# A change to a kernel

A Trainium2 kernel in raw Bass. Each change is traced through the code before it is run; then its result is given, and at the end why.

## The inputs

From the reference program:

~~~python
kernel_name = 'mk_hybrid_d1_jaxref_r8_39ab5f'
~~~

The reference program's inputs, by name, type and shape:

~~~text
L0_attn_a_content: float32 [4, 1024, 128]
L0_attn_a_Wq: float32 [128, 128]
L0_attn_a_Wk: float32 [128, 128]
L0_attn_a_Wv: float32 [128, 128]
L0_attn_b_w_qkv: float32 [384, 128]
L0_attn_b_w_out: float32 [128, 128]
L0_attn_b_b_out: float32 [128]
L0_ffn_router_w: float32 [128, 8]
L0_ffn_expert_bias: float32 [8]
L0_ffn_w1: float32 [8, 128, 128]
L0_ffn_w2: float32 [8, 128, 128]
L0_ffn_w3: float32 [8, 128, 128]
L0_ffn_sw1: float32 [128, 128]
L0_ffn_sw2: float32 [128, 128]
L0_ffn_sw3: float32 [128, 128]
~~~

## The kernel

This version passes the check below. Parts that the changes do not touch are left out, as marked.

~~~python
from contextlib import ExitStack
import numpy as np
import concourse.bass as bass
from concourse import mybir
F32 = mybir.dt.float32
BF16 = mybir.dt.bfloat16
F32R = mybir.dt.float32r
ALU = mybir.AluOpType
ACT = mybir.ActivationFunctionType
AX = mybir.AxisListType
P = 128
B = 4
S = 1024
D = 128
HD = 8
NG = 4
GH = 4
GR = GH * HD
NT = S // P
TILES = B * NT
CHUNK = 512
CT = CHUNK // P
CHUNKS = B * S // CHUNK
HALVES = S // CHUNK
E = 8
NE = E + 1
PRODUCTS = 3
ROWS = PRODUCTS * HD
MAXROW = ROWS
TILE_ROWS = 32
LIMBS = 2
SLOTS = 4
HEADS = NG * GH
EPS = 1e-5
SCALE = float(HD) ** -0.5
DMA = 16
class Buffers:
    pass
def allocate(nc, ctx):
    m = Buffers()
    def sb(name, shape, dt=F32):
        return ctx.enter_context(nc.sbuf_tensor(name, shape, dt))
    m.x = sb("x", [P, TILES * D])
    m.attn = sb("attn", [P, TILES * D])
    m.ident = sb("ident", [P, P])
# ... lines 46 to 63 left out
    m.expo = sb("expo", [P, CT])
    m.qx = sb("qx", [P, SLOTS, S], F32R)
    m.kx = sb("kx", [P, SLOTS, S], F32R)
    m.vg = sb("vg", [P, TILES, HEADS, HD + 1])
    m.causal = sb("causal", [P, P])
    m.w01 = sb("w01", [P, HD + 1])
    m.ps_one = ctx.enter_context(nc.psum_tensor("ps_one", [P, 2, CHUNK], F32))
    m.ps_two = ctx.enter_context(nc.psum_tensor("ps_two", [P, 2, 2 * CHUNK], F32))
    m.ps_sum = ctx.enter_context(nc.psum_tensor("ps_sum", [P, 2, CHUNK], F32))
    m.qk_rows = nc.dram_tensor("qk_rows", (B, 2, PRODUCTS, P, S), F32R, kind="Internal").ap()
    m.passed_dve, m.passed_pool = (ctx.enter_context(nc.semaphore(name)) for name in ("passed_dve", "passed_pool"))
    return m
def tile_cols(tile):
    return bass.ds(tile * D, D)
def chunk_cols(chunk):
    return bass.ds(chunk * CHUNK, CHUNK)
def hold(eng, sem, value, passed):
    eng.wait_ge(sem, value)
    eng.sem_inc(passed, 1)
def over_chunks(eng, body, lead=0, start=0):
    for t in range(-lead, CHUNKS):
        body(t, t, lambda k: 0 <= t + k < CHUNKS)
def moment_semaphores(nc, ctx, tag):
    def sem(name):
        return ctx.enter_context(nc.semaphore(f"{tag}_{name}"))
    s = Buffers()
    s.moments = sem("moments")
    s.stats_done = sem("stats_done")
    s.stats_kept = sem("stats_kept")
    s.shifted = sem("shifted")
    s.rstd_done = sem("rstd_done")
    return s
def moments(dve, m, s, chunk, h):
    tile_sums(dve, m, s, chunk, h)
    tile_moments(dve, m, s, chunk, h)
def tile_sums(dve, m, s, chunk, h):
    hold(dve, s.rstd_done, chunk + 1, m.passed_dve)
    for t in range(CT):
        dve.bn_stats(m.stats[:, h, t, :], m.x[:, tile_cols(chunk * CT + t)]).then_inc(s.moments, 1)
def tile_moments(dve, m, s, chunk, h):
    hold(dve, s.moments, chunk * CT + CT, m.passed_dve)
    for t in range(CT):
        dve.bn_aggr(m.mv[:, h, t, :], m.stats[:, h, t, :]).then_inc(s.stats_done, 1)
    hold(dve, s.stats_done, chunk * CT + CT, m.passed_dve)
    dve.tensor_copy(m.mean[:, bass.ds(chunk * CT, CT)], m.mv[:, h, :, 0]).then_inc(s.stats_kept, 1)
def deviations(pool, m, s, chunk, h):
    hold(pool, s.stats_kept, chunk + 1, m.passed_pool)
    pool.tensor_scalar(m.shifted[:, h, :], m.mv[:, h, :, 1], EPS, 0.0, ALU.add, ALU.add).then_inc(s.shifted, 1)
    hold(pool, s.shifted, chunk + 1, m.passed_pool)
    pool.tensor_tensor(m.rstd[:, bass.ds(chunk * CT, CT)], m.shifted[:, h, :], m.expo[:, :],
                       ALU.pow).then_inc(s.rstd_done, 1)
def setup(nc, m, a):
    with ExitStack() as ctx:
        x_loaded = [ctx.enter_context(nc.semaphore(f"x_loaded{b}")) for b in range(B)]
        loaded = ctx.enter_context(nc.semaphore("loaded"))
        cleared = ctx.enter_context(nc.semaphore("cleared"))
# ... lines 120 to 127 left out
        def _(sp):
            for b in range(B):
                sp.dma_start(m.x[:, b * NT * D:(b + 1) * NT * D].rearrange("p (t d) -> p t d", d=D),
                             a["x"][b, :, :].rearrange("(t p) d -> p t d", p=P)).then_inc(x_loaded[b], DMA)
            for out, src in loads:
                sp.dma_start(out, src).then_inc(loaded, DMA)
            sp.wait_ge(loaded, DMA * len(loads))
        @block.gpsimd
        def _(pool):
            pool.memset(m.ident[:, :], 0.0).then_inc(cleared, 1)
            pool.memset(m.w01[:, :], 0.0).then_inc(cleared, 1)
            pool.memset(m.causal[:, :], 1.0).then_inc(cleared, 1)
            pool.memset(m.expo[:, :], -0.5)
            pool.memset(m.vg[:, :, :, HD:HD + 1], 1.0)
            pool.memset(m.gates[:, :, E:NE], 1.0)
            pool.wait_ge(cleared, 3)
            pool.affine_select(out=m.causal[:, :], in_=m.causal[:, :], compare_op=ALU.is_ge, fill=0.0,
                               base=0, pattern=[[1, P]], channel_multiplier=-1)
            pool.affine_select(out=m.ident[:, :], in_=m.ident[:, :], compare_op=ALU.not_equal, fill=1.0,
                               base=0, pattern=[[-1, P]], channel_multiplier=1)
            pool.memset(m.w01[:, HD:HD + 1], 1.0)
            pool.memset(m.kx[:, :, :].bitcast(F32), 1.0)
            pool.sem_inc(s.rstd_done, 2)
            for chunk in range(CHUNKS):
                deviations(pool, m, s, chunk, chunk % 2)
        @block.vector
        def _(dve):
            for chunk in range(CHUNKS):
                dve.wait_ge(x_loaded[chunk // HALVES], DMA)
                moments(dve, m, s, chunk, chunk % 2)
def norm_semaphores(nc, ctx, tag):
    def sem(name):
        return ctx.enter_context(nc.semaphore(f"{tag}_{name}"))
    s = Buffers()
    s.xn_done = sem("xn_done")
    s.turned = sem("turned")
    s.xt_done = sem("xt_done")
    return s
def norm_dve_apply(dve, m, s, chunk, low):
    if low >= 2:
        dve.wait_ge(s.turned, chunk - 1)
    for t in range(CT):
        tile = chunk * CT + t
        dve.tensor_scalar(m.xn[:, low % 2, t * P:(t + 1) * P], m.x[:, tile_cols(tile)],
                          m.mean[:, bass.ds(tile, 1)], m.rstd[:, bass.ds(tile, 1)],
                          ALU.subtract, ALU.mult).then_inc(s.xn_done, 1)
def norm_pe_turn(pe, m, s, chunk, low):
    h = low % 2
    pe.wait_ge(s.xn_done, chunk * CT + CT)
    if low >= 2:
        pe.wait_ge(s.xt_done, chunk - 1)
    for t in range(CT):
        last = pe.transpose(m.ps_one[:, h, t * P:(t + 1) * P], m.xn[:, h, t * P:(t + 1) * P], m.ident[:, :])
    last.then_inc(s.turned, 1)
LOADS = 2 * GH
def project(nc, m, layer, later):
    rope = layer == "b"
    with ExitStack() as ctx:
        def sem(name):
            return ctx.enter_context(nc.semaphore(f"{layer}p_{name}"))
        def sb(name, shape, dt=F32):
            return ctx.enter_context(nc.sbuf_tensor(f"{layer}p_{name}", shape, dt))
# ... lines 190 to 197 left out
        low_done = sem("low_done")
        stored = [sem(f"stored{slot}") for slot in range(SLOTS)]
        limbs = sb("limbs", [P, SLOTS, LIMBS, 2 * CHUNK], F32R)
        prod_c = sb("prod_c", [P, 2, 2 * CHUNK])
        prod_s = sb("prod_s", [P, 2 * CHUNK])[:, :]
        USES = 2 if rope else 1
        def source(h):
            return prod_c[:, h, :] if rope else m.ps_two[:, h, :]
        block = ctx.enter_context(nc.Block())
        @block.sync
        def _(sp):
            for out, src in later:
                sp.dma_start(out, src).then_inc(later_loaded, DMA)
            for chunk in range(CHUNKS):
                b, h = divmod(chunk, HALVES)
                slot = chunk % SLOTS
                for limb, limb_done in ((0, high), (1, low_done)):
                    sp.wait_ge(limb_done, chunk + 1)
                    for c, order in enumerate(((0, 0, 1), (0, 1, 0))):
                        for row in range(PRODUCTS):
                            if order[row] == limb:
                                sp.dma_start(m.qk_rows[b, c, row, :, h * CHUNK:(h + 1) * CHUNK].bitcast(F32),
                                             limbs[:, slot, limb, c * CHUNK:(c + 1) * CHUNK].bitcast(F32)
                                             ).then_inc(stored[slot], DMA)
            for slot in range(SLOTS):
                sp.wait_ge(stored[slot], DMA * 2 * PRODUCTS * (CHUNKS // SLOTS))
            if later:
                sp.wait_ge(later_loaded, DMA * len(later))
        @block.gpsimd
        def _(pool):
            if rope:
                for chunk in range(CHUNKS):
                    pool.wait_ge(product, chunk * 2 + 2)
                    pool.tensor_tensor(prod_c[:, chunk % 2, :], prod_c[:, chunk % 2, :], prod_s, ALU.add
                                       ).then_inc(rotated, 1)
        @block.vector
        def _(dve):
            def body(t, low, has):
                if has(3):
                    norm_dve_apply(dve, m, s, t + 3, low + 3)
                if rope and has(1):
                    chunk, h = t + 1, (t + 1) % 2
                    if chunk >= 2:
                        dve.wait_ge(low_done, chunk - 1)
                    for n in range(2):
                        if n and chunk >= 1:
                            dve.wait_ge(rotated, chunk)
                        dve.wait_ge(qk_done, chunk * 2 + n + 1)
                        table = m.rope[:, n, h * CHUNK:(h + 1) * CHUNK].unsqueeze(1).to_broadcast([P, 2, CHUNK])
                        dve.tensor_tensor((prod_s if n else prod_c[:, h, :]).rearrange("p (i n) -> p i n", i=2),
                                          m.ps_two[:, n, :].rearrange("p (i n) -> p i n", i=2), table,
                                          ALU.mult).then_inc(product, 1)
                if has(0):
                    dve.wait_ge(high, t + 1)
                    dve.tensor_tensor(limbs[:, t % SLOTS, 1, :], source(t % 2), limbs[:, t % SLOTS, 0, :].bitcast(F32),
                                      ALU.subtract).then_inc(low_done, 1)
            over_chunks(dve, body, lead=3)
        @block.scalar
        def _(act):
            def body(t, low, has):
                if has(3):
                    h = (t + 3) % 2
                    act.wait_ge(s.turned, t + 4)
                    act.activation(m.xt[:, h, :], m.ps_one[:, h, :], ACT.Copy).then_inc(s.xt_done, 1)
                if has(1):
                    chunk, h = t + 1, (t + 1) % 2
                    if chunk >= SLOTS:
                        act.wait_ge(stored[chunk % SLOTS], DMA * 2 * PRODUCTS * (chunk // SLOTS))
                    if rope:
                        act.wait_ge(rotated, chunk + 1)
                    else:
                        act.wait_ge(qk_done, chunk + 1)
                    act.activation(limbs[:, chunk % SLOTS, 0, :], source(h), ACT.Copy).then_inc(high, 1)
                    act.wait_ge(v_done, chunk + 1)
                    act.activation(m.vg[:, chunk * CT:(chunk + 1) * CT, :, 0:HD],
                                   m.ps_sum[:, h, :].rearrange("p (t h d) -> p t h d", t=CT, h=HEADS),
                                   ACT.Copy).then_inc(v_copied, 1)
            over_chunks(act, body, lead=3)
        @block.tensor
        def _(pe):
            def body(t, low, has):
                if has(1):
                    norm_pe_turn(pe, m, s, t + 1, low + 1)
                if has(0):
                    h = t % 2
                    pe.wait_ge(s.xt_done, t + 1)
                    for n in range(USES):
                        slot = n if rope else h
                        if rope and t >= 1:
                            pe.wait_ge(product, t * 2 + n - 1)
                        if not rope and t >= 2:
                            pe.wait_ge(low_done, t - 1)
                        for i in range(2):
                            last = pe.matmul(m.ps_two[:, slot, i * CHUNK:(i + 1) * CHUNK],
                                             m.w_q[:, i, n, :], m.xt[:, h, :], start=True, stop=True)
                        last.then_inc(qk_done, 1)
                    if t >= 2:
                        pe.wait_ge(v_copied, t - 1)
                    for k in range(CT):
                        last = pe.matmul(m.ps_sum[:, h, k * D:(k + 1) * D], m.xt[:, h, k * P:(k + 1) * P],
                                         m.w_v[:, :], start=True, stop=True, skip_group_check=True)
                    last.then_inc(v_done, 1)
            over_chunks(pe, body, lead=1)
UNITS = NT * HALVES * 2
EXPS = HALVES * NT * GH
BLOCKS = HALVES * NT
GROUPS = B * NG
LEAD = 12
SUMS_AT = 6
PROB_SLOTS = 4
E_BANKS = 3
def heads_of(unit):
    pair = unit % 2
    return 2 * pair, 2 * pair + 1
def tile_half_of(unit):
    return divmod(unit // 2, HALVES)
def ring_uses():
    uses = {}
    total = GROUPS * UNITS
    for unit in range(total):
        uses.setdefault(max(unit - UNITS - LEAD, -1), []).append(("scores", unit))
        if unit % UNITS == 1 and unit >= UNITS:
            uses[max(unit - UNITS - LEAD, -1)].append(("maxima", unit // UNITS - 1))
    uses.setdefault(total - UNITS - LEAD + 1, []).append(("maxima", GROUPS - 1))
    for n in range(GROUPS - 1):
        uses.setdefault((n + 1) * UNITS + SUMS_AT, []).append(("sums", n))
    uses.setdefault(GROUPS * UNITS, []).append(("sums", GROUPS - 1))
    count = 0
    out = {}
    for step in sorted(uses):
        out[step] = []
        for kind, which in uses[step]:
            out[step].append((kind, which, count))
            count += 1
    return out
def attend(nc, m, layer):
    masked_after = layer == "a"
    uses = ring_uses()
    maxima_use = {which: count for at in uses.values() for kind, which, count in at if kind == "maxima"}
    with ExitStack() as ctx:
        def sem(name):
            return ctx.enter_context(nc.semaphore(f"{layer}t_{name}"))
        def sb(name, shape, dt=F32):
            return ctx.enter_context(nc.sbuf_tensor(f"{layer}t_{name}", shape, dt))
        group_loaded = [sem(f"group_loaded{slot}") for slot in range(SLOTS)]
        filled = sem("filled")
        taken = sem("taken")
        combined = sem("combined")
        split = sem("split")
        max_loaded = sem("max_loaded")
        e_filled = sem("e_filled")
        exp_done = sem("exp_done")
        masked = sem("masked")
        pv_done = sem("pv_done")
        acc_copied = sem("acc_copied")
        o_step = sem("o_step")
        mom = moment_semaphores(nc, ctx, f"{layer}tm") if masked_after else None
        negmax = sb("negmax", [P, 2, HALVES, GH * NT])
        lowest = sb("lowest", [P, GH * NT])
        turned_max = sb("turned_max", [GH * NT, P])
        mlimbs = sb("mlimbs", [GH * NT, LIMBS, P], F32R)
        probs = sb("probs", [P, PROB_SLOTS, GH, CHUNK])
        pdiag = sb("pdiag", [P, 2, GH, P])
        sums = sb("sums", [P, S])
        recip = sb("recip", [P, NT, GH, 1])
        heads = sb("heads", [P, NT, GH, HD])
        e_banks = (m.ps_one[:, 0, :], m.ps_one[:, 1, :], m.ps_sum[:, 1, :])
        acc = m.ps_sum[:, 0, :]
        block = ctx.enter_context(nc.Block())
        def pieces_of(j, half):
            lo, hi, edge = half * CHUNK, (half + 1) * CHUNK, (j + 1) * P
            if not masked_after or edge <= lo:
                return [("all", lo, hi)]
            if edge > hi:
                return [("ones", lo, hi)]
            return [("ones", lo, edge)] + ([("all", edge, hi)] if edge < hi else []) + [("diagonal", j * P, edge)]
        def diagonal(blk):
            return masked_after and blk % BLOCKS % NT // CT == blk % BLOCKS // NT
        def diagonals(blk):
            return sum(diagonal(k) for k in range(blk))
        @block.sync
        def _(sp):
            def load_group(n):
                b, g = divmod(n, NG)
                if n >= SLOTS:
                    sp.wait_ge(e_filled, EXPS * (n - SLOTS + 1))
                for c, dst in enumerate((m.qx, m.kx)):
                    for h in range(GH):
                        first = (g * GH + h) * HD
                        sp.dma_start(dst[TILE_ROWS * h:TILE_ROWS * h + ROWS, n % SLOTS, :].bitcast(F32),
                                     m.qk_rows[b, c, :, first:first + HD, :].bitcast(F32)).then_inc(group_loaded[n % SLOTS], DMA)
            def load_maxima(n):
                for limb in range(LIMBS):
                    sp.wait_ge(split, LIMBS * n + limb + 1)
                    for h in range(GH):
                        row = TILE_ROWS * h + MAXROW + limb
                        sp.dma_start(m.qx[row:row + 1, n % SLOTS, :].bitcast(F32).rearrange("p (t q) -> p t q", q=P),
                                     mlimbs[h * NT:(h + 1) * NT, limb, :].bitcast(F32)).then_inc(max_loaded, DMA)
            for n in range(3):
                load_group(n)
            load_maxima(0)
            for n in range(GROUPS):
                if n + 3 < GROUPS:
                    load_group(n + 3)
                if n + 1 < GROUPS:
                    load_maxima(n + 1)
        @block.gpsimd
        def _(pool):
            def split_max(n):
                pool.wait_ge(taken, maxima_use[n] + 1)
                if n:
                    pool.wait_ge(max_loaded, DMA * LIMBS * GH * n)
                pool.tensor_scalar(mlimbs[:, 0, :], turned_max[:, :], 1.0, 0.0, ALU.mult, ALU.add).then_inc(split, 1)
                pool.wait_ge(split, LIMBS * n + 1)
                pool.tensor_tensor(mlimbs[:, 1, :], turned_max[:, :], mlimbs[:, 0, :].bitcast(F32),
                                   ALU.subtract).then_inc(split, 1)
            if masked_after:
                pool.sem_inc(mom.rstd_done, 2)
            split_max(0)
            if not masked_after:
                for b in range(B):
                    x = m.x[:, b * NT * D:(b + 1) * NT * D].rearrange("p (t d) -> p t d", d=D)
                    pool.tensor_tensor(x, x, m.b_out[:, :].unsqueeze(1).to_broadcast([P, NT, D]), ALU.add)
            for blk in range(GROUPS * BLOCKS):
                n, j = blk // BLOCKS, blk % NT
                if diagonal(blk):
                    d = diagonals(blk)
                    pool.wait_ge(exp_done, GH * (blk + 1))
                    if d >= 2:
                        earlier = [k for k in range(blk) if diagonal(k)][-2]
                        pool.wait_ge(pv_done, earlier + 1)
                    at = j % CT * P
                    pool.tensor_tensor(pdiag[:, d % 2, :, :], probs[:, blk % PROB_SLOTS, :, at:at + P],
                                       m.causal[:, :].unsqueeze(1).to_broadcast([P, GH, P]),
                                       ALU.mult).then_inc(masked, 1)
                if blk % BLOCKS == (UNITS - LEAD) // 2 + 1 and n + 1 < GROUPS:
                    split_max(n + 1)
                if masked_after and n % NG == 0 and n and blk % BLOCKS == 8:
                    for h in range(HALVES):
                        deviations(pool, m, mom, (n // NG - 1) * HALVES + h, h)
            if masked_after:
                for h in range(HALVES):
                    deviations(pool, m, mom, (B - 1) * HALVES + h, h)
        @block.scalar
        def _(act):
            def copy_sums(n, half):
                act.wait_ge(pv_done, BLOCKS * n + NT * (half + 1))
                act.activation(sums[:, half * CHUNK:(half + 1) * CHUNK], acc, ACT.Copy).then_inc(acc_copied, 1)
            for blk in range(GROUPS * BLOCKS):
                if blk >= PROB_SLOTS:
                    act.wait_ge(pv_done, blk - PROB_SLOTS + 1)
                for k, h in enumerate((2, 3, 0, 1)):
                    count = blk * GH + k
                    act.wait_ge(e_filled, count + 1)
                    act.activation(probs[:, blk % PROB_SLOTS, h, :], e_banks[count % E_BANKS], ACT.Exp, scale=SCALE
                                   ).then_inc(exp_done, 1)
                    if k == 1 and blk >= NT + 1 and (blk - 1) % NT == 0:
                        copy_sums(*divmod((blk - 1) // NT - 1, HALVES))
            copy_sums(GROUPS - 1, HALVES - 1)
        @block.vector
        def _(dve):
            def take_max(unit, slot, count):
                n, u = divmod(unit, UNITS)
                i, half = tile_half_of(u)
                first = heads_of(u)[0] * NT + i
                dve.wait_ge(filled, count + 1)
                dve.tensor_reduce(negmax[:, n % 2, half, first:first + NT + 1:NT],
                                  m.ps_two[:, slot, :].rearrange("p (h k) -> p h k", h=2),
                                  AX.X, ALU.max, negate=True).then_inc(taken, 1)
            def combine(n, count):
                dve.wait_ge(taken, count)
                if n:
                    dve.wait_ge(split, LIMBS * n)
                dve.tensor_tensor(lowest[:, :], negmax[:, n % 2, 0, :], negmax[:, n % 2, 1, :],
                                  ALU.min).then_inc(combined, 1)
            def copy_max(slot, count):
                dve.wait_ge(filled, count + 1)
                dve.tensor_copy(turned_max[:, :], m.ps_two[0:GH * NT, slot, 0:P]).then_inc(taken, 1)
            def finish(n, slot, count):
                b, g = divmod(n, NG)
                dve.wait_ge(filled, count + 1)
                src = m.ps_two[:, slot, :].rearrange("p (t h r) -> p t h r", t=NT, h=GH)
                dve.reciprocal(recip[:, :, :, :], src[:, :, :, HD:HD + 1]).then_inc(o_step, 1)
                dve.wait_ge(o_step, n * 3 + 1)
                dve.tensor_tensor(heads[:, :, :, :], src[:, :, :, 0:HD],
                                  recip[:, :, :, :].to_broadcast([P, NT, GH, HD]), ALU.mult).then_inc(taken, 1)
                dve.wait_ge(taken, count + 1)
                dest = m.x if masked_after else m.attn
                cols = dest[:, b * NT * D:(b + 1) * NT * D]
                cols = cols.rearrange("p (t d) -> p t d", t=NT)[:, :, g * GR:(g + 1) * GR]
                flat = heads[:, :, :, :].rearrange("p t h d -> p t (h d)")
                if masked_after:
                    dve.tensor_tensor(cols, cols, flat, ALU.add).then_inc(o_step, 2)
                else:
                    dve.tensor_copy(cols, flat).then_inc(o_step, 2)
            def sequence_moments(n, step):
                h = step // 2
                if step == 0:
                    dve.wait_ge(o_step, n * 3)
                (tile_moments if step % 2 else tile_sums)(dve, m, mom, (n // NG - 1) * HALVES + h, h)
            for step in range(-1, GROUPS * UNITS + 1):
                for kind, which, count in uses.get(step, ()):
                    slot = count % 2
                    if kind == "scores":
                        take_max(which, slot, count)
                        if which % UNITS == 0 and which:
                            combine(which // UNITS - 1, count)
                    elif kind == "maxima":
                        if which == GROUPS - 1:
                            combine(which, count)
                        copy_max(slot, count)
                    else:
                        finish(which, slot, count)
                n = step // UNITS
                after = step % UNITS - SUMS_AT
                if masked_after and n % NG == 0 and 0 < n < GROUPS and after in (2, 4, 6, 8):
                    sequence_moments(n, after // 2 - 1)
            if masked_after:
                for step in range(4):
                    sequence_moments(GROUPS, step)
        @block.tensor
        def _(pe):
            def score(unit, slot, count):
                n, u = divmod(unit, UNITS)
                i, half = tile_half_of(u)
                if u == 0:
                    pe.wait_ge(group_loaded[n % SLOTS], DMA * LOADS * (n // SLOTS + 1))
                if count >= 2:
                    pe.wait_ge(taken, count - 1)
                for bank, h in enumerate(heads_of(u)):
                    rows = slice(TILE_ROWS * h, TILE_ROWS * h + ROWS)
                    last = pe.matmul(m.ps_two[:, slot, bank * CHUNK:(bank + 1) * CHUNK],
                                     m.qx[rows, n % SLOTS, i * P:(i + 1) * P],
                                     m.kx[rows, n % SLOTS, half * CHUNK:(half + 1) * CHUNK], start=True, stop=True)
                last.then_inc(filled, 1)
            def turn_max(n, slot, count):
                pe.wait_ge(taken, count - 1)
                pe.wait_ge(combined, n + 1)
                pe.transpose(m.ps_two[0:GH * NT, slot, 0:P], lowest[:, :], m.ident[:, :]).then_inc(filled, 1)
            def turn_sums(n, slot, count):
                pe.wait_ge(acc_copied, HALVES * (n + 1))
                pe.wait_ge(taken, count - 1)
                for t in range(NT):
                    last = pe.transpose(m.ps_two[:, slot, t * P:(t + 1) * P], sums[:, t * P:(t + 1) * P],
                                        m.ident[:, :])
                last.then_inc(filled, 1)
            def exponents(blk, k):
                n, half, j = blk // BLOCKS, blk % BLOCKS // NT, blk % NT
                h, count = (2, 3, 0, 1)[k], blk * GH + k
                rows = slice(TILE_ROWS * h, TILE_ROWS * h + MAXROW + LIMBS)
                if count >= E_BANKS:
                    pe.wait_ge(exp_done, count - E_BANKS + 1)
                pe.matmul(e_banks[count % E_BANKS], m.kx[rows, n % SLOTS, j * P:(j + 1) * P],
                          m.qx[rows, n % SLOTS, half * CHUNK:(half + 1) * CHUNK], start=True, stop=True
                          ).then_inc(e_filled, 1)
            def weigh(blk):
                n, half, j = blk // BLOCKS, blk % BLOCKS // NT, blk % NT
                b, g = divmod(n, NG)
                pe.wait_ge(exp_done, GH * (blk + 1))
                if j == 0 and blk:
                    pe.wait_ge(acc_copied, blk // NT)
                pieces = pieces_of(j, half)
                for k, (kind, q0, q1) in enumerate(pieces):
                    if kind == "diagonal":
                        pe.wait_ge(masked, diagonals(blk) + 1)
                    width = HD if kind == "diagonal" else HD + 1
                    for h in range(GH):
                        w = m.w01[:, :] if kind == "ones" else m.vg[:, b * NT + j, g * GH + h, 0:width]
                        src = (pdiag[:, diagonals(blk) % 2, h, :] if kind == "diagonal" else
                               probs[:, blk % PROB_SLOTS, h, q0 - half * CHUNK:q1 - half * CHUNK])
                        last = pe.matmul(acc[32 * h:32 * h + width, q0 - half * CHUNK:q1 - half * CHUNK], w, src,
                                         start=j == 0 and k == 0, stop=j == NT - 1 and k == len(pieces) - 1,
                                         skip_group_check=True)
                last.then_inc(pv_done, 1)
            def ring(step):
                for kind, which, count in uses.get(step, ()):
                    slot = count % 2
                    if kind == "scores":
                        score(which, slot, count)
                    elif kind == "maxima":
                        turn_max(which, slot, count)
                    else:
                        turn_sums(which, slot, count)
            ring(-1)
            for step in range(GROUPS * UNITS):
                blk, part = divmod(step, 2)
                ring(step)
                if step % UNITS == 0:
                    pe.wait_ge(max_loaded, DMA * LIMBS * GH * (step // UNITS + 1))
                for k in range(2):
                    exponents(blk, part * 2 + k)
                if part and blk:
                    weigh(blk - 1)
            weigh(GROUPS * BLOCKS - 1)
            ring(GROUPS * UNITS)
def project_out(nc, m):
    with ExitStack() as ctx:
        def sem(name):
            return ctx.enter_context(nc.semaphore(f"o_{name}"))
        s = moment_semaphores(nc, ctx, "o")
        copied = sem("copied")
        turned = sem("turned")
        at_done = sem("at_done")
        mixed = sem("mixed")
        added = sem("added")
        block = ctx.enter_context(nc.Block())
        @block.scalar
        def _(act):
            def body(t, low, has):
                if has(2):
                    if low + 2 >= 2:
                        act.wait_ge(turned, t + 1)
                    act.activation(m.xn[:, low % 2, :], m.attn[:, chunk_cols(t + 2)], ACT.Copy).then_inc(copied, 1)
                if has(1):
                    h = (low + 1) % 2
                    act.wait_ge(turned, t + 2)
                    act.activation(m.xt[:, h, :], m.ps_one[:, h, :], ACT.Copy).then_inc(at_done, 1)
            over_chunks(act, body, lead=2)
        @block.tensor
        def _(pe):
            def body(t, low, has):
                if has(1):
                    h = (low + 1) % 2
                    pe.wait_ge(copied, t + 2)
                    for k in range(CT):
                        last = pe.transpose(m.ps_one[:, h, k * P:(k + 1) * P], m.xn[:, h, k * P:(k + 1) * P],
                                            m.ident[:, :])
                    last.then_inc(turned, 1)
                if has(0):
                    h = low % 2
                    pe.wait_ge(at_done, t + 1)
                    if low >= 2:
                        pe.wait_ge(added, t - 1)
                    for k in range(CT):
                        last = pe.matmul(m.ps_two[:, h, k * D:(k + 1) * D], m.xt[:, h, k * P:(k + 1) * P],
                                         m.w_out[:, :], start=True, stop=True, skip_group_check=True)
                    last.then_inc(mixed, 1)
            over_chunks(pe, body, lead=1, start=2)
        @block.gpsimd
        def _(pool):
            pool.sem_inc(s.rstd_done, 2)
            over_chunks(pool, lambda t, low, has: deviations(pool, m, s, t, low % 2))
        @block.vector
        def _(dve):
            def body(t, low, has):
                if has(1):
                    x = m.x[:, chunk_cols(t + 1)]
                    dve.wait_ge(mixed, t + 2)
                    dve.tensor_tensor(x, x, m.ps_two[:, (low + 1) % 2, 0:CHUNK], ALU.add).then_inc(added, 1)
                if has(0):
                    if low >= 0:
                        hold(dve, added, t + 1, m.passed_dve)
                    moments(dve, m, s, t, low % 2)
            over_chunks(dve, body, lead=1)
class ExpertOperands:
    def __init__(self, nc, ctx, layer):
        def sb(name, shape):
            return ctx.enter_context(nc.sbuf_tensor(f"{layer}_{name}", shape, F32R))
        self.x_hi, self.x_lo = (sb(name, [P, B * S]) for name in ("x_hi", "x_lo"))
        self.w_hi, self.w_lo = (sb(name, [P, 2, NE, D]) for name in ("w_hi", "w_lo"))
def route(nc, m, ops, layer):
    with ExitStack() as ctx:
        def sem(name):
            return ctx.enter_context(nc.semaphore(f"{layer}r_{name}"))
# ... lines 662 to 664 left out
        w_high = sem("w_high")
        scored, taken = sem("scored"), sem("taken")
        step, exped, ranked = sem("step"), sem("exped"), sem("ranked")
        room = ctx.enter_context(nc.sbuf_tensor(f"{layer}r_room", [P, (8 * E + 4) * TILES], F32))
        def scratch(n):
            return room[:, n * TILES * E:(n + 1) * TILES * E].rearrange("p (t e) -> p t e", e=E)
# ... lines 671 to 674 left out
        def _(pool):
            for e in range(E):
                pool.memset(rank[:, :, e:e + 1], float(E - e)).then_inc(ranked, 1)
            for n, w in enumerate((m.w1, m.w3)):
                pool.tensor_scalar(ops.w_hi[:, n, :, :], w[:, :, :], 1.0, 0.0, ALU.mult, ALU.add).then_inc(w_high, 1)
                pool.wait_ge(w_high, n + 1)
                pool.tensor_tensor(ops.w_lo[:, n, :, :], w[:, :, :], ops.w_hi[:, n, :, :].bitcast(F32), ALU.subtract)
        @block.scalar
        def _(act):
            def body(t, low, has):
                h = low % 2
                act.wait_ge(s.turned, t + 1)
                if low >= 2:
                    act.wait_ge(scored, t - 1)
                act.activation(m.xt[:, h, :], m.ps_one[:, h, :], ACT.Copy).then_inc(s.xt_done, 1)
                act.activation(ops.x_hi[:, chunk_cols(t)], m.ps_one[:, h, :], ACT.Copy).then_inc(kept, 1)
            over_chunks(act, body, start=2)
            act.wait_ge(step, 2)
            act.activation(prob, prob, ACT.Exp).then_inc(exped, 1)
        @block.tensor
        def _(pe):
            def body(t, low, has):
                if has(1):
                    if low + 1 >= 2:
                        pe.wait_ge(x_split, t)
                    norm_pe_turn(pe, m, s, t + 1, low + 1)
                if has(0):
                    h = low % 2
                    pe.wait_ge(s.xt_done, t + 1)
                    if low >= 2:
                        pe.wait_ge(taken, t - 1)
                    for k in range(CT):
                        last = pe.matmul(m.ps_sum[:, h, k * E:(k + 1) * E], m.xt[:, h, k * P:(k + 1) * P],
                                         m.w_router[:, :], start=True, stop=True, skip_group_check=True)
                    last.then_inc(scored, 1)
            over_chunks(pe, body, lead=1, start=2)
        @block.vector
        def _(dve):
            flat = room[:, 0:TILES * E]
            def body(t, low, has):
                if has(0):
                    dve.wait_ge(kept, t + 1)
                    dve.tensor_tensor(ops.x_lo[:, chunk_cols(t)], m.ps_one[:, low % 2, :],
                                      ops.x_hi[:, chunk_cols(t)].bitcast(F32), ALU.subtract).then_inc(x_split, 1)
                if has(2):
                    norm_dve_apply(dve, m, s, t + 2, low + 2)
                if has(0):
                    dve.wait_ge(scored, t + 1)
                    dve.tensor_copy(flat[:, bass.ds(t * (CT * E), CT * E)], m.ps_sum[:, low % 2, 0:CT * E]
                                    ).then_inc(taken, 1)
            over_chunks(dve, body, lead=2)
            def wide(k):
                return small[:, k, :].unsqueeze(2).to_broadcast([P, TILES, E])
            done = [0]
            def chain(ins):
                done[0] += 1
                ins.then_inc(step, 1)
                dve.wait_ge(step, done[0])
            dve.wait_ge(taken, CHUNKS)
            chain(dve.tensor_reduce(small[:, 0, :], logits, AX.X, ALU.max))
            chain(dve.tensor_tensor(prob, logits, wide(0), ALU.subtract))
            dve.wait_ge(exped, 1)
            chain(dve.tensor_reduce(small[:, 1, :], prob, AX.X, ALU.add))
            chain(dve.reciprocal(small[:, 1, :], small[:, 1, :]))
            chain(dve.tensor_tensor(prob, prob, wide(1), ALU.mult))
            bias = m.e_bias[:, :].unsqueeze(1).to_broadcast([P, TILES, E])
            chain(dve.tensor_tensor(sel, prob, bias, ALU.add))
            dve.wait_ge(ranked, E)
            for src, out in ((sel, hot), (sel2, hot2)):
                chain(dve.tensor_reduce(small[:, 2, :], src, AX.X, ALU.max))
                chain(dve.tensor_tensor(eq, src, wide(2), ALU.is_equal))
                chain(dve.tensor_tensor(eq, eq, rank, ALU.mult))
                chain(dve.tensor_reduce(small[:, 3, :], eq, AX.X, ALU.max))
                chain(dve.tensor_tensor(out, rank, wide(3), ALU.is_equal))
                if out is hot:
                    chain(dve.scalar_tensor_tensor(sel2, hot, -3.0e38, sel, ALU.mult, ALU.add))
            chain(dve.tensor_tensor(hot, hot, hot2, ALU.add))
            chain(dve.tensor_tensor(m.gates[:, :, 0:E], hot, prob, ALU.mult))
def experts(nc, m, ops, layer, out, loads):
    last_layer = out is not None
    UNITS = HALVES * NE
    with ExitStack() as ctx:
        def sem(name):
            return ctx.enter_context(nc.semaphore(f"{layer}e_{name}"))
        def sb(name, shape, dt=F32):
            return ctx.enter_context(nc.sbuf_tensor(f"{layer}e_{name}", shape, dt))
# ... lines 761 to 766 left out
        if last_layer:
            stored = [sem(f"stored{h}") for h in range(2)]
            acc_free = sem("acc_free")
        else:
            loaded = sem("loaded")
            put = sem("put")
# ... lines 773 to 779 left out
        def _(pe):
            def hidden(b, k):
                h, e = divmod(k, NE)
                x_hi, x_lo = (x[:, bass.ds((b * 2 + h) * CHUNK, CHUNK)] for x in (ops.x_hi, ops.x_lo))
                for w in range(2):
                    for i, (weights, x) in enumerate(((ops.w_hi, x_hi), (ops.w_hi, x_lo), (ops.w_lo, x_hi))):
                        last = pe.matmul(m.ps_two[:, k % 2, w * CHUNK:(w + 1) * CHUNK], weights[:, w, e, :], x, start=i == 0, stop=i == 2)
                last.then_inc(h_done, 1)
            def output(b, k):
                e, unit = k % NE, b * UNITS + k
                pe.wait_ge(a_done, unit + 1)
                pe.wait_ge(acc_done, (unit + 1) * CT)
                for t in range(CT):
                    last = pe.matmul(m.ps_one[:, k % 2, t * D:(t + 1) * D], hid[:, k % 2, t * P:(t + 1) * P],
                                     m.w2[:, e, :], start=True, stop=True, skip_group_check=True)
                last.then_inc(y_done, 1)
            def body(b, last=False):
                for k in range(UNITS):
                    if k + 1 < UNITS:
                        hidden(b, k + 1)
                    elif not last:
                        hidden(b + 1, 0)
                    output(b, k)
            hidden(0, 0)
            with pe.Fori(0, B - 1) as b:
                body(b)
            body(B - 1, last=True)
        @block.scalar
        def _(act):
            with act.Fori(0, B) as b:
                for k in range(UNITS):
                    act.wait_ge(h_done, b * UNITS + k + 1)
                    act.activation(silu[:, k % 2, :], m.ps_two[:, k % 2, 0:CHUNK], ACT.Silu).then_inc(s_done, 1)
        if not last_layer:
            @block.gpsimd
            def _(pool):
                pool.sem_inc(s.rstd_done, 2)
                over_chunks(pool, lambda t, low, has: deviations(pool, m, s, t, low % 2))
        @block.vector
        def _(dve):
            def begin(b, h):
                chunk = b * 2 + h
                if last_layer:
                    dve.wait_ge(acc_free, chunk + 1)
                dve.tensor_copy(acc[:, h, :], m.x[:, chunk_cols(chunk)]).then_inc(begun, 1)
                dve.tensor_copy(gate[:, h, :, :].rearrange("p t e -> p (t e)"),
                                gates_flat[:, bass.ds(chunk * (CT * NE), CT * NE)]).then_inc(begun, 1)
            def gather(b, k):
                h, e = divmod(k, NE)
                before = (b * UNITS + k) * CT
                dve.wait_ge(y_done, b * UNITS + k + 1)
                if e == 0:
                    dve.wait_ge(begun, (b * 2 + h) * 2 + 2)
                dve.wait_ge(acc_done, before + 2 * CT)
                for t in range(CT):
                    part = acc[:, h, t * D:(t + 1) * D]
                    dve.scalar_tensor_tensor(part, m.ps_one[:, k % 2, t * D:(t + 1) * D], gate[:, h, t, e:e + 1],
                                             part, ALU.mult, ALU.add).then_inc(acc_done, 1)
            def finish(b, h, step):
                chunk = b * 2 + h
                if step == 0:
                    hold(dve, acc_done, (b * UNITS + (h + 1) * NE + 2) * CT, m.passed_dve)
                    dve.tensor_copy(m.x[:, chunk_cols(chunk)], acc[:, h, :]).then_inc(put, 1)
                elif step == 1:
                    dve.wait_ge(put, chunk + 1)
                    tile_sums(dve, m, s, chunk, h)
                else:
                    tile_moments(dve, m, s, chunk, h)
            def body(b, first=False, last=False):
                for k in range(UNITS):
                    dve.wait_ge(s_done, b * UNITS + k + 1)
                    dve.tensor_tensor(hid[:, k % 2, :], silu[:, k % 2, :], m.ps_two[:, k % 2, CHUNK:2 * CHUNK],
                                      ALU.mult).then_inc(a_done, 1)
                    if k:
                        gather(b, k - 1)
                    elif not first:
                        gather(b - 1, UNITS - 1)
                    if not last_layer and k < 3 and not first:
                        finish(b - 1, 1, k)
                    if not last_layer and NE <= k < NE + 3:
                        finish(b, 0, k - NE)
                    if k == NE // 2:
                        begin(b, 1)
                    if k == NE + NE // 2 and not last:
                        begin(b + 1, 0)
            dve.sem_inc(acc_done, 2 * CT)
            begin(0, 0)
            body(0, first=True)
            with dve.Fori(0, B - 2) as b:
                body(b + 1)
            body(B - 1, last=True)
            gather(B - 1, UNITS - 1)
            if not last_layer:
                for step in range(3):
                    finish(B - 1, 1, step)
        @block.sync
        def _(sp):
            if last_layer:
                sp.sem_inc(acc_free, 2)
                rows = out.rearrange("b (h t p) d -> p b h t d", p=P, t=CT)
                with sp.Fori(0, B) as b:
                    for h in range(2):
                        sp.wait_ge(acc_done, (b * UNITS + (h + 1) * NE + 2) * CT)
                        sp.dma_start(rows[:, bass.ds(b, 1), h, :, :].rearrange("p b t d -> p (b t) d"),
                                     acc[:, h, :].rearrange("p (t d) -> p t d", t=CT)).then_inc(stored[h], DMA)
                        sp.wait_ge(stored[h], DMA * (b + 1))
                        sp.sem_inc(acc_free, 1)
            else:
                for dst, src in loads:
                    sp.dma_start(dst, src).then_inc(loaded, DMA)
                sp.wait_ge(loaded, DMA * len(loads))
def build(nc, a, out):
    with ExitStack() as ctx:
# ... lines 893 to 931 left out
def _rope_tables():
    half = HD // 2
    inv = (1.0 / 10000.0 ** (np.arange(0, HD, 2, dtype=np.float32) / np.float32(HD))).astype(np.float32)
    angle = (np.arange(S, dtype=np.float32)[:, None] * inv[None, :]).astype(np.float32).astype(np.float64)
    cos, sin = np.cos(angle).T, np.sin(angle).T
    rows = np.stack([np.concatenate([cos, cos]), np.concatenate([-sin, sin])])
    rows = np.broadcast_to(rows[:, None, :, :], (2, HEADS, 2 * half, S)).reshape(2, P, S)
    return np.ascontiguousarray(rows.transpose(1, 0, 2)).astype(np.float32)
def kernel(**inputs):
    import concourse.bacc as bacc
    from concourse.bass_utils import run_bass_kernel_spmd
    nc = bacc.Bacc("TRN2", target_bir_lowering=False, num_devices=1)
    arrays = {f"in_{k}": np.ascontiguousarray(v) for k, v in _layout({k: np.asarray(v) for k, v in inputs.items()}).items()}
    arrays["in_rope"] = _rope_tables()
    args = {k[3:]: nc.dram_tensor(k, v.shape, F32, kind="ExternalInput").ap() for k, v in arrays.items()}
    out = nc.dram_tensor("out_dram", (B, S, D), F32, kind="ExternalOutput").ap()
    build(nc, args, out)
    r = run_bass_kernel_spmd(nc, [arrays], core_ids=[0])
    return r.results[0]["out_dram"]
~~~

## The check

Each version is built for the chip and then run in the instruction-level simulator with its race detector on. The run must end, and the outputs must be finite and agree with the reference within bounds. A version can fail by a data race, a semaphore race, a deadlock, NaN or inf, wrong values, a read of memory that it has not written, or a refusal by the build. The simulator fills memory that was never written with NaN and refuses most reads of bytes that still belong to an earlier tile.

## Change 1, to the kernel above

~~~diff
--- before.py
+++ after.py
@@ -306,11 +306,8 @@
 SUMS_AT = 6
 PROB_SLOTS = 4
 E_BANKS = 3
-def heads_of(unit):
-    pair = unit % 2
-    return 2 * pair, 2 * pair + 1
-def tile_half_of(unit):
-    return divmod(unit // 2, HALVES)
+def tile_head_of(unit):
+    return unit // GH, (0, 2, 1, 3)[unit % GH]
 def ring_uses():
     uses = {}
     total = GROUPS * UNITS
@@ -342,7 +339,6 @@
         group_loaded = [sem(f"group_loaded{slot}") for slot in range(SLOTS)]
         filled = sem("filled")
         taken = sem("taken")
-        combined = sem("combined")
         split = sem("split")
         max_loaded = sem("max_loaded")
         e_filled = sem("e_filled")
@@ -352,8 +348,7 @@
         acc_copied = sem("acc_copied")
         o_step = sem("o_step")
         mom = moment_semaphores(nc, ctx, f"{layer}tm") if masked_after else None
-        negmax = sb("negmax", [P, 2, HALVES, GH * NT])
-        lowest = sb("lowest", [P, GH * NT])
+        negmax = sb("negmax", [P, 2, GH * NT])
         turned_max = sb("turned_max", [GH * NT, P])
         mlimbs = sb("mlimbs", [GH * NT, LIMBS, P], F32R)
         probs = sb("probs", [P, PROB_SLOTS, GH, CHUNK])
@@ -458,20 +453,14 @@
         def _(dve):
             def take_max(unit, slot, count):
                 n, u = divmod(unit, UNITS)
-                i, half = tile_half_of(u)
-                first = heads_of(u)[0] * NT + i
+                i, h = tile_head_of(u)
                 dve.wait_ge(filled, count + 1)
-                dve.tensor_reduce(negmax[:, n % 2, half, first:first + NT + 1:NT],
-                                  m.ps_two[:, slot, :].rearrange("p (h k) -> p h k", h=2),
+                dve.tensor_reduce(negmax[:, n % 2, h * NT + i:h * NT + i + 1], m.ps_two[:, slot, :],
                                   AX.X, ALU.max, negate=True).then_inc(taken, 1)
-            def combine(n, count):
-                dve.wait_ge(taken, count)
+            def copy_max(n, slot, count):
+                dve.wait_ge(filled, count + 1)
                 if n:
                     dve.wait_ge(split, LIMBS * n)
-                dve.tensor_tensor(lowest[:, :], negmax[:, n % 2, 0, :], negmax[:, n % 2, 1, :],
-                                  ALU.min).then_inc(combined, 1)
-            def copy_max(slot, count):
-                dve.wait_ge(filled, count + 1)
                 dve.tensor_copy(turned_max[:, :], m.ps_two[0:GH * NT, slot, 0:P]).then_inc(taken, 1)
             def finish(n, slot, count):
                 b, g = divmod(n, NG)
@@ -500,12 +489,8 @@
                     slot = count % 2
                     if kind == "scores":
                         take_max(which, slot, count)
-                        if which % UNITS == 0 and which:
-                            combine(which // UNITS - 1, count)
                     elif kind == "maxima":
-                        if which == GROUPS - 1:
-                            combine(which, count)
-                        copy_max(slot, count)
+                        copy_max(which, slot, count)
                     else:
                         finish(which, slot, count)
                 n = step // UNITS
@@ -517,23 +502,23 @@
                     sequence_moments(GROUPS, step)
         @block.tensor
         def _(pe):
-            def score(unit, slot, count):
+            def score(unit, half, slot, count):
                 n, u = divmod(unit, UNITS)
-                i, half = tile_half_of(u)
-                if u == 0:
-                    pe.wait_ge(group_loaded[n % SLOTS], DMA * LOADS * (n // SLOTS + 1))
-                if count >= 2:
-                    pe.wait_ge(taken, count - 1)
-                for bank, h in enumerate(heads_of(u)):
-                    rows = slice(TILE_ROWS * h, TILE_ROWS * h + ROWS)
-                    last = pe.matmul(m.ps_two[:, slot, bank * CHUNK:(bank + 1) * CHUNK],
-                                     m.qx[rows, n % SLOTS, i * P:(i + 1) * P],
-                                     m.kx[rows, n % SLOTS, half * CHUNK:(half + 1) * CHUNK], start=True, stop=True)
-                last.then_inc(filled, 1)
+                i, h = tile_head_of(u)
+                if half == 0:
+                    if u == 0:
+                        pe.wait_ge(group_loaded[n % SLOTS], DMA * LOADS * (n // SLOTS + 1))
+                    if count >= 2:
+                        pe.wait_ge(taken, count - 1)
+                rows = slice(TILE_ROWS * h, TILE_ROWS * h + ROWS)
+                done = pe.matmul(m.ps_two[:, slot, half * CHUNK:(half + 1) * CHUNK],
+                                 m.qx[rows, n % SLOTS, i * P:(i + 1) * P],
+                                 m.kx[rows, n % SLOTS, half * CHUNK:(half + 1) * CHUNK], start=True, stop=True)
+                if half:
+                    done.then_inc(filled, 1)
             def turn_max(n, slot, count):
                 pe.wait_ge(taken, count - 1)
-                pe.wait_ge(combined, n + 1)
-                pe.transpose(m.ps_two[0:GH * NT, slot, 0:P], lowest[:, :], m.ident[:, :]).then_inc(filled, 1)
+                pe.transpose(m.ps_two[0:GH * NT, slot, 0:P], negmax[:, n % 2, :], m.ident[:, :]).then_inc(filled, 1)
             def turn_sums(n, slot, count):
                 pe.wait_ge(acc_copied, HALVES * (n + 1))
                 pe.wait_ge(taken, count - 1)
@@ -569,27 +554,32 @@
                                          start=j == 0 and k == 0, stop=j == NT - 1 and k == len(pieces) - 1,
                                          skip_group_check=True)
                 last.then_inc(pv_done, 1)
-            def ring(step):
+            def ring(step, half):
                 for kind, which, count in uses.get(step, ()):
                     slot = count % 2
                     if kind == "scores":
-                        score(which, slot, count)
-                    elif kind == "maxima":
+                        if step >= 0:
+                            score(which, half, slot, count)
+                        elif half:
+                            score(which, 0, slot, count)
+                            score(which, 1, slot, count)
+                    elif half and kind == "maxima":
                         turn_max(which, slot, count)
-                    else:
+                    elif half:
                         turn_sums(which, slot, count)
-            ring(-1)
+            ring(-1, 1)
             for step in range(GROUPS * UNITS):
                 blk, part = divmod(step, 2)
-                ring(step)
+                ring(step, 0)
                 if step % UNITS == 0:
                     pe.wait_ge(max_loaded, DMA * LIMBS * GH * (step // UNITS + 1))
-                for k in range(2):
-                    exponents(blk, part * 2 + k)
+                exponents(blk, part * 2)
+                ring(step, 1)
+                exponents(blk, part * 2 + 1)
                 if part and blk:
                     weigh(blk - 1)
             weigh(GROUPS * BLOCKS - 1)
-            ring(GROUPS * UNITS)
+            ring(GROUPS * UNITS, 1)
 def project_out(nc, m):
     with ExitStack() as ctx:
         def sem(name):
~~~

### Trace

1. Hunks in diff order.
- `tile_head_of` replaces `heads_of` and `tile_half_of`: a unit becomes one query tile and one head over all 1024 keys.
- Semaphore `combined` goes.
- `negmax` shrinks to [P, 2, 32] and `lowest` goes, so SBUF use falls.
- `take_max` reduces both banks of a `ps_two` slot into one `negmax` column.
- `combine` goes, with its waits on `taken` and `split`; `copy_max` takes `n` and gains the `split` wait.
- The DVE dispatch loses both calls of `combine`.
- `score` becomes two half calls; `filled` rises on half 1 only.
- `turn_max` loses `combined` and transposes `negmax[:, n % 2, :]`.
- `ring(step, half)` runs around the first of the two `exponents`.

2. Index coverage. UNITS = 8*2*2 = 32. `unit // GH` gives i = 0..7 and the tuple gives heads 0, 2, 1, 3, so u = 0 writes column 0, u = 1 writes column 16, u = 31 has i = 7, h = 3 and writes column 31. Each of 32 columns is written once per group. That order h*NT + i matches `mlimbs[h * NT:(h + 1) * NT, ...]`. The score matmuls fill columns 0..511 and 512..1023 of the slot with the two key halves, so one negated max over 1024 equals the old min of two negated maxima. Values agree.

3. Operand legality. The reduce reads [128, 1024] fp32 from PSUM and writes a [128, 1] SBUF column; one PSUM input is allowed. Each half matmul writes 512 fp32, exactly one bank, as the Trainium skill's PSUM page requires. The transpose takes [128, 32] in and gives [32, 128] out, the shape `lowest` had. Nothing is refused here.

4. Does the split of `score` spoil the slot protocol? Half 0 waits `taken >= count - 1`, which covers count-2, the last user of that slot. Half 1 follows it on the PE queue, and the TensorE page states that matmuls complete in program order, so `filled` on half 1 covers both banks. The `exponents` between go to `ps_one` and `ps_sum[:, 1, :]`, other banks. At step -1, `ring(-1, 1)` issues both halves together. Closed for the `ps_two` slots.

5. Order in a step with two uses. For step 21, `ring(21, 0)` issues half 0 of unit 65 only; `ring(21, 1)` issues half 1 of unit 65, then `turn_max(1)`. The DVE walks the same order, score then maximum. For step 38 the sums likewise come after the score. `filled` rises in count order.

6. Can the delayed half 1 deadlock? At step 32n, half 0 is issued, PE waits for `max_loaded` of group n, then half 1. Group n's maximum is in step 32(n-1)+21, earlier, and for n = 0 in step -1. `split_max(n)` on the pool waits only `taken` of that earlier use, and sits at block 11 of group n-1. `exponents` waits on `exp_done`, whose ACT waits are `e_filled` and `pv_done`, not DVE work. No cycle appears.

7. `turned_max` overwrite. `copy_max(n)` waits `split >= 2n`, so both pool reads of group n-1 have finished. The wait is the one that the removed `combine` used to supply. Group n-1's splits are already issued before step 32(n-1)+21 needs them: block 11 of group n-2. Closed.

8. `negmax` overwrite. `take_max` of group n+2 writes the buffer of group n, after DVE has passed `copy_max(n)`'s `wait_ge(filled, count + 1)`. That wait follows the transpose, so the write after read is ordered.

9. The opposite direction: what orders all of `take_max` for group n before the transpose reads `negmax`? Formerly `combine` waited `taken >= count` and `turn_max` waited `combined >= n + 1`. Now only `pe.wait_ge(taken, count - 1)` remains. Since each use adds one to `taken`, that value proves counts 0..count-2 complete.
- Group 0: step -1 holds units 0..43, with maxima 0 after unit 33. Units 0..33 have counts 0..33 and maxima 0 has count 34. The wait is `taken >= 33`, so counts 0..32 are complete, including unit 31. Ordered, with one unit to spare.
- Middle group n = 1: maxima comes after unit 65, the second unit of group 2. The wait leaves out only unit 65's take; unit 63, the last one needed, is covered.
- Last group, 15: there are no further units to put ahead. It is scheduled separately.

10. The last group in numbers. total = 16*32 = 512. Unit 511 has step 511-32-12 = 467. `uses.setdefault(total - UNITS - LEAD + 1, [])` puts maxima 15 at step 469. Does any use fall between and raise the count? Sums steps are 32(n+1)+6: 454 for n = 13 and 486 for n = 14. None lies in 468 or 469. So maxima 15's count, C, is directly after unit 511's, C-1. `turn_max` waits `taken >= C - 1`, which proves counts through C-2, that is unit 510. Unit 511's reduce raises `taken` to C, which is not awaited.

11. Which bytes? Unit 511: u = 31, i = 7, h = 3, column 31 of `negmax[:, 1, :]`. The transpose on PE reads `negmax[:, 1, :]`, columns 0..31. The write is on DVE, the read on PE, with no increment between them that PE awaits.

12. Does another wait give the order? After `filled` of unit 511 in step 467, PE runs the second exponent of 467 and `weigh(232)`, then 468, then the first exponent of 469, then `turn_max(15)`. Their waits are `exp_done`, `masked`, and `acc_copied` only at j = 0 (block 232 has j = 0). `exp_done` and `acc_copied` come from ACT, which waits `e_filled` and `pv_done`. `masked` comes from the pool, whose last DVE-dependent wait concerns an earlier maximum. None includes unit 511's reduce. No half-0 `score` follows unit 511 either, so no newer `taken` wait arrives. The intervening matmuls make the reduce likely finished in time, but time is not an order.

13. The deletion in the DVE dispatch confirms the special case: `if which == GROUPS - 1: combine(which, count)` supplied `wait_ge(taken, count)`, with count = C, for this group alone. Its wait went with it. The DVE's in-order queue does not order PE.

14. Forecast. Steps 4 to 8 close. The one fault is steps 9 to 13: an unordered write of `negmax` column 31 by DVE against the PE transpose in group 15, present in the first `attend` on every schedule as a missing order. The race detector should name it, before any value could differ. The values may well be right by timing, so wrong values rank second.

Verdict before the run: it fails with a data race (chance of passing: 5 in 100).

### Result

The version failed with a data race.

~~~text
RaceCondition: Single-core race (core 0)
READ(at_negmax) without proper synchronization with prior op WRITE(at_negmax) which is DVE instruction #735, but this READ is only synchronized with DVE instructions through #734.
Prior Instruction I-5021 : DVE TensorReduce wait:S[at_filled]>=541 out=[dt.float32@at_negmax_set+63:[[64, 128], [1, 1]]] in=[dt.float32@ps_two_set:[[2048, 128], [1, 1024]]] op=AluOpType.max axis=AxisListType.X negate=True  update:S[at_taken]++1
Current Instruction I-10803 :  PE Matmult wait:S[at_taken]>=540 out=[dt.float32@ps_two_set+1024:[[2048, 32], [1, 128]]] in=[dt.float32@ident_set:[[128, 128], [1, 128]], dt.float32@at_negmax_set+32:[[64, 128], [1, 32]]] start_tensor_calc=True stop_tensor_calc=True is_transpose=True tile_size=(128, 32) tile_position=(0, 0)  update:S[at_filled]++1
~~~

## Trying a fix

Steps 9 to 13 found it. Step 10's C is 541: DVE #735 is unit 511's reduce, the message's update of `at_taken` to 541, while PE's transpose awaits only 540. Column 31 is the unordered byte range. For group 15, `turn_max` must await `count`.

~~~diff
--- before.py
+++ after.py
@@ -518,5 +518,5 @@
                     done.then_inc(filled, 1)
             def turn_max(n, slot, count):
-                pe.wait_ge(taken, count - 1)
+                pe.wait_ge(taken, count if n == GROUPS - 1 else count - 1)
                 pe.transpose(m.ps_two[0:GH * NT, slot, 0:P], negmax[:, n % 2, :], m.ident[:, :]).then_inc(filled, 1)
             def turn_sums(n, slot, count):
~~~

Group 15 now waits for 541 on `taken`, so unit 511's reduce precedes the transpose; earlier groups have a unit of the next group in front and keep `count - 1`. No deadlock: unit 511's `filled` is already issued, and its reduce needs nothing later from PE. No space or count changes. The remaining risk is a second fault hidden behind this first stop, perhaps in layer b, though both layers share the code. Chance of passing: 92 in 100.

The patched version passed the check.

The patched version passed, so the run bears out the missing wait, and the check found no second fault behind it; the patched version was not run on a chip. The patch cures the fault: it adds the one completion that the transpose needs, and only for group 15. It gives up the unsafe overlap of that transpose with unit 511's reduce, and keeps the rest of the change.

## Why change 1 failed

The deciding rule, in the Trainium skill's architecture overview, is that engines run in parallel and synchronize only through semaphores. Before the change, `combine` waited `taken` at `count` on DVE, and PE waited for its result through `combined`. A chip has the same unordered access in the failing version and could transpose an old column 31; whether it does depends on timing (not run).

The trace in hindsight. Steps 9 to 11 decided it, with step 13 naming the removed protection. Two statements are false. Step 6 says `split_max(n)` waits only `taken`, but for n above 0 it also waits `max_loaded` for the groups before n, and it waits its own first `split`; these do not depend on the half 1 issued in step 32n, which belongs to a unit of group n+1, so its conclusion stands. Step 12 lists `masked` among the waits of the stretch, but `weigh(232)` has half 1 and j = 0, so it has no diagonal piece and does not await `masked`; that leaves one wait fewer, and its conclusion stands too. The patched version settles, for the simulator only, the doubts closed in steps 4 to 8 about slot reuse, deadlock, and the overwrites of `turned_max` and `negmax`. Whether the values would have been right by timing, as step 14 supposes, is not run.

To carry over. When a change deletes a ready semaphore, recount the remaining wait against the last producer in every group, and separately for the final group, where no later work may push the count past it. A wait that frees a ring slot two uses back does not cover the use immediately before.
